# A change to a kernel

A Trainium2 kernel in Tile. Each change is traced through the code before it is run; then its result is given, and at the end why.

## The inputs

From the reference program:

~~~python
kernel_name = 'mk_gnn_ffn_d1_gnn_r16_7a6314'
~~~

The reference program's inputs, by name, type and shape:

~~~text
x: float32 [3125, 256]
src: int32 [103125]
dst: int32 [103125]
L0_gnn_W1: float32 [256, 256]
L0_gnn_b1: float32 [256]
L0_gnn_W2: float32 [256, 256]
L0_gnn_b2: float32 [256]
L0_gnn_prelu_a: float32 []
L0_ffn_gate_w: float32 [256, 8]
L0_ffn_gate_b: float32 [8]
L0_ffn_W1: float32 [8, 256, 512]
L0_ffn_b1: float32 [8, 512]
L0_ffn_W2: float32 [8, 512, 256]
L0_ffn_b2: float32 [8, 256]
~~~

## The kernel

This version passes the check below. Parts that the changes do not touch are left out, as marked.

~~~python
from contextlib import ExitStack
import concourse.bass as bass
import concourse.tile as tile
from concourse import mybir
from concourse.masks import make_identity
from concourse._compat import with_exitstack
F32 = mybir.dt.float32
FR = mybir.dt.float32r
BF = mybir.dt.bfloat16
F16 = mybir.dt.float16
I32 = mybir.dt.int32
AF = mybir.ActivationFunctionType
# ... lines 13 to 20 left out
NT = 25
# ... lines 22 to 54 left out
):
# ... lines 56 to 61 left out
    NT = -(-N // P)
# ... lines 63 to 75 left out
    keep = ctx.enter_context(tc.tile_pool(name="keep", bufs=1))
# ... lines 77 to 89 left out
    acc = keep.tile([P, NT, D + 1], F32, name="acc")
# ... lines 91 to 97 left out
    ps_a = scat.enter_context(tc.tile_pool(name="ps_a", bufs=2, space=bass.MemoryType.PSUM))
# ... lines 99 to 194 left out
    before = []
    for g in range(NG):
# ... lines 197 to 211 left out
        now = []
        for c in range(G):
# ... lines 214 to 220 left out
            for o in now:
# ... lines 222 to 228 left out
            now.append(d)
        before = now
# ... lines 231 to 235 left out
    with tc.tile_pool(name="ablk", bufs=2) as ap_, tc.tile_pool(name="cw_", bufs=2) as cwk, tc.tile_pool(
        name="at", bufs=4
    ) as atp, tc.tile_pool(name="ps_t", bufs=2, space=bass.MemoryType.PSUM) as ps_t, tc.tile_pool(
# ... lines 239 to 241 left out
    ) as ps_p:
        TG = 4
        groups = [list(range(a, min(a + TG, NT))) for a in range(0, NT, TG)]
        def conv(layer):
            wd = D + 1 if layer == 0 else D
            for h in range(NT):
# ... lines 248 to 256 left out
                def turned(g):
# ... lines 258 to 260 left out
                    at = atp.tile([P, TG, P], F32, name="at")
                    nc.scalar.copy(at[:, : len(g), :], pt[:, : len(g), :])
                    return at
                pe = ps_e.tile([P, D + 1], F32, name="pe")
                nxt = turned(groups[0])
                for i, g in enumerate(groups):
                    at = nxt
                    if i + 1 < len(groups):
                        nxt = turned(groups[i + 1])
                    for j, n in enumerate(g):
                        nc.tensor.matmul(
                            pe[:, :wd], at[:, j, :], xw[:, n, :wd], start=(n == 0), stop=(n == NT - 1)
# ... lines 273 to 279 left out
                for n in range(NT):
# ... lines 281 to 284 left out
                    if h == 0:
                        nc.vector.tensor_copy(acc[:, n, :wd], po[:, :wd])
                    else:
                        nc.vector.tensor_tensor(acc[:, n, :wd], po[:, :wd], acc[:, n, :wd], op=ALU.add)
        conv(0)
        nc.vector.tensor_scalar(inv_n, acc[:, :, D], 1.0, None, op0=ALU.max)
# ... lines 291 to 294 left out
        for t in range(NT):
            u = cwk.tile([P, D], F32, name="u")
            nc.vector.scalar_tensor_tensor(
                u, acc[:, t, :D], inv_n[:, t : t + 1], gb[0], op0=ALU.mult, op1=ALU.add
# ... lines 299 to 313 left out
    def prepare(ts):
# ... lines 315 to 317 left out
        for j, t in enumerate(ts):
# ... lines 319 to 321 left out
            nc.vector.scalar_tensor_tensor(
                u, acc[:, t, :D], inv_n[:, t : t + 1], gb[1], op0=ALU.mult, op1=ALU.add
# ... lines 324 to 327 left out
            nc.vector.tensor_tensor(acc[:, t, :D], xt, o, op=ALU.add)
            xf = wk.tile([P, D], F32, name="xf")
            layernorm(xf, acc[:, t, :D], wk)
# ... lines 331 to 359 left out
        for j, t in enumerate(ts):
# ... lines 361 to 366 left out
            nc.vector.tensor_tensor(acc[:, t, :D], pb, acc[:, t, :D], op=ALU.add)
        return xfT, cw
    def experts(ts, xfT, cw):
        n = len(ts)
        w = n * P
        for e in range(E):
# ... lines 373 to 382 left out
            for j, t in enumerate(ts):
                py = ps_y.tile([P, D], F32, name="py")
# ... lines 385 to 389 left out
                nc.vector.scalar_tensor_tensor(
                    acc[:, t, :D], py, cw[:, j, e : e + 1], acc[:, t, :D], op0=ALU.mult, op1=ALU.add
                )
        for t in ts:
            r = rows_of(t)
            nc.sync.dma_start(out[t * P : t * P + r, :], acc[0:r, t, :D])
    blocks = [list(range(a, min(a + TB, NT))) for a in range(0, NT, TB)]
    ready = prepare(blocks[0])
    for i, ts in enumerate(blocks):
        now = ready
        if i + 1 < len(blocks):
            ready = prepare(blocks[i + 1])
        experts(ts, *now)
# ... lines 403 to 407 left out
def _main(ctx, tc, nc, a, out, seen):
    def pool(name, bufs, side="left", **kw):
        return tc.tile_pool(name=name, bufs=bufs, side=side, **kw)
    def apart(now, before, why):
        for o in before:
            tc.declare_no_dep(now.ins, o.ins, reason=why)
        before.append(now)
# ... lines 415 to 517 left out
    def norm_b(c):
        xt = xts.pop(c)
# ... lines 520 to 634 left out
    def advance(k):
        while mms and k:
            if next(mms[0], 0) == 0:
                mms.pop(0)
            else:
                k -= 1
    for b in range(13):
# ... lines 642 to 659 left out
        build(b, k2s.pop(b), step)
# ... lines 661 to 706 left out
    def to_nodes(c, steps):
        c0, w = CH[c]
        acc = [ps_a.tile([P, 512], F32, name=f"acc{k}") for k in range(2)]
        pd = ps_p.tile([P, 512], F32, name="pd", tag="pp")
        for g in range(5):
            ab, ar = ready.pop(g) if c == 0 and g in ready else spread(c0, w, g)
# ... lines 713 to 715 left out
            for q in range(5):
                t = 5 * g + q
                m = P if t < 24 else NR
                for k in range(2):
                    for j in range(2):
                        nc.tensor.matmul(acc[k][:, 0:w], efH[0:m, t, j, k * P : k * P + P], ar[0:m, q, 0:w],
                                         start=(t == 0 and j == 0), stop=(t == NT - 1 and j == 1))
            nc.tensor.matmul(pd[:, 0:w], ones, dp[:, 0:w], start=(g == 0), stop=(g == 4))
            if steps:
                steps.pop(0)()
# ... lines 726 to 730 left out
        for k in range(2):
            gf = wk2.tile([P, 512], F32, name="gf")
            nc.vector.tensor_tensor(gf[:, 0:w], acc[k][:, 0:w], drow[:, 0:w], op=ALU.mult)
# ... lines 734 to 792 left out
    for b in range(13):
        k = 2 if b < 12 else 1
        c0, w = 256 * b, 128 * k
        acc = [ps_a.tile([P, 512], F32, name=f"acc{q}") for q in range(k)]
        for n0 in (0, 10, 20):
# ... lines 798 to 805 left out
            for q in range(k):
                m = P if k == 2 else NR
                for n in range(nn):
                    for j in range(2):
                        v = slice(0, D) if j == 0 else slice(D + 2, W)
                        nc.tensor.matmul(acc[q][0:m, 0:D], ar[:, n, q * P : q * P + m], xw2[:, n0 + n, v],
                                         start=(n0 + n + j == 0), stop=(n0 + n == NT - 1 and j == 1))
        for q in range(k):
            split_ef(2 * b + q, P if k == 2 else NR, acc[q][:, 0:D], None)
# ... lines 815 to 912 left out
    def store(early=False):
        while stores:
            o, i = stores.pop(0)
# ... lines 916 to 930 left out
    def finish1(b, accs):
        k, t, r = span(b)
        u = F[b][1][0:r, 0:k]
        for q in range(k):
            nc.vector.scalar_tensor_tensor(u[:, q], accs[q][0:r, 0:D], dinv[0:r, t + q : t + q + 1], u[:, q],
                                           op0=ALU.mult, op1=ALU.add)
            yield
        xf = gn.tile([P, 2, D], F32, name="xf", bufs=2)
        nc.scalar.activation(xf[0:r, 0:k], u, AF.Relu, scale=-1.0)
        F[b].append(xf)
    def finish2(b):
        k, t, r = span(b)
        xt, lb, xf = F[b]
        u, x2 = lb[0:r, 0:k], xt[0:r, 0:k]
        nc.vector.scalar_tensor_tensor(u, xf[0:r, 0:k], oma[0:r], u, op0=ALU.mult, op1=ALU.add)
        yield
        nc.vector.tensor_tensor(x2, u, x2, op=ALU.add)
        yield
        stores.append((rows_of(out, b), x2))
        st2 = gn.tile([P, 2, 6], F32, name="st2", bufs=2)
        mv2 = gn.tile([P, 2, 2], F32, name="mv2", bufs=2)
        for q in range(k):
            nc.vector.bn_stats(st2[0:r, q], x2[:, q])
            yield
        for q in range(k):
            nc.vector.bn_aggr(mv2[0:r, q], st2[0:r, q])
            yield
        F[b].append(mv2)
# ... lines 959 to 964 left out
    def finish3(b):
        k, t, r = span(b)
        xt, lb, xf, mv2, rs2 = F[b]
        nc.vector.reciprocal(rs2[0:r, 0:k], rs2[0:r, 0:k])
        yield
        for q in range(k):
            nc.vector.tensor_scalar(xf[0:r, q], xt[0:r, q], mv2[0:r, q, 0:1], rs2[0:r, q : q + 1],
                                    op0=ALU.subtract, op1=ALU.mult)
            yield
        stores.append((rows_of(lnd[:, 0:D], b), xf[0:r, 0:k]))
# ... lines 975 to 984 left out
    def finish4(b):
        k, t, r = span(b)
        xfT, pt = F[b]
        nc.vector.tensor_tensor(xfT[:, 1, 0:k, :, 0:r], pt[:, 0:k, :, 0:r], xfT[:, 0, 0:k, :, 0:r], op=ALU.subtract)
        yield
# ... lines 990 to 1000 left out
    def finish5(b):
        k, t, r = span(b)
        pg = F.pop(b)
        nc.vector.tensor_tensor(lgA[0:r, t : t + k], pg[0:r, 0:k], gateb[0:r, None].to_broadcast([r, k, E]), op=ALU.add)
        yield
# ... lines 1006 to 1075 left out
        pos = gw.tile([P, GT, 2], F32, name="pos")[:, 0:k]
        nc.vector.tensor_reduce(pos, mp, AX.X, ALU.add)
        yield 200
        si = gw.tile([P, GT, 2], I32, name="si")[:, 0:k]
        nc.vector.tensor_scalar(si, pos, 1.0 / P, -63.5 / P, op0=ALU.mult, op1=ALU.add)
        yield 100
        sf = sfA[:, i : i + k]
        nc.vector.tensor_copy(sf, si)
        yield 100
        nc.vector.scalar_tensor_tensor(p2A[:, i : i + k], sf[:, :, :, None].to_broadcast([P, k, 2, 2]), float(-P),
                                       pos[:, :, :, None].to_broadcast([P, k, 2, 2]), op0=ALU.mult, op1=ALU.add)
        yield 100
    sq2 = gc.tile([P, NT, 2, 2], F16, name="sq2")
    now = [0]
    def places(n, early):
        s0, s1 = (0, EARLY) if early else (EARLY, SLOTS)
        pc = ps_q.tile([P, E], F32, name="pc", tag="pp")
        nc.tensor.matmul(pc, oneb, base[-1][:, 0], start=True, stop=True)
        yield None
        f = gw.tile([P, 1, E], F32, name="f")
        fi = gw.tile([P, E], I32, name="fi")
        nc.vector.tensor_scalar(fi, pc, 1.0 / P, (-63.5 if early else 63.5) / P, op0=ALU.mult, op1=ALU.add)
        yield 80
        nc.vector.tensor_copy(f[:, 0], fi)
        yield 80
        if not early:
            nc.vector.tensor_tensor(f, f, used, op=ALU.subtract)
            yield 80
        le = gw.tile([P, E, E], F32, name="le")
        nc.vector.tensor_tensor(le, lo, f.to_broadcast([P, E, E]), op=ALU.mult)
        yield 130
        cend = gw.tile([P, 1, E], F32, name="cend")
        nc.vector.tensor_reduce(cend[:, 0, :], le, AX.X, ALU.add)
        yield 130
        S7, ns = E - 1, s1 - s0
        past = gw.tile([1, SLOTS - EARLY, S7], BF, name="past")[:, 0:ns]
        nc.vector.tensor_tensor(past, sl_f[:, 0:ns].to_broadcast([1, ns, S7]),
                                cend[0:1, :, 0:S7].to_broadcast([1, ns, S7]), op=ALU.is_ge)
        yield 7 * ns + 60
        se = gw.tile([1, SLOTS - EARLY], F32, name="se")[:, 0:ns]
        nc.vector.tensor_reduce(se, past, AX.X, ALU.add)
        yield 7 * ns + 60
        nc.vector.tensor_copy(tabs[:, s0:s1], se)
        nc.vector.tensor_tensor(cend, cend, f, op=ALU.subtract)
        yield 150
        if early:
            nc.vector.tensor_scalar(used, cend, -1.0, float(EARLY), op0=ALU.mult, op1=ALU.add)
            yield 80
            nc.vector.tensor_scalar(used, used, 0.0, None, op0=ALU.max)
            yield 80
            nc.vector.tensor_tensor(used, used, f, op=ALU.min)
            yield 80
        else:
            nc.vector.tensor_tensor(cend, cend, used, op=ALU.subtract)
            yield 80
        par = gw.tile([P, 2, E], BF, name="par")
        nc.vector.tensor_copy(par[:, 0], used[:, 0])
        nc.vector.tensor_copy(par[:, 1], cend[:, 0])
        yield 150
        ms = gw.tile([P, 2 * NT, 2], F32, name="ms")[:, 0 : 2 * n]
        for q0 in range(0, 2 * n, 26):
            k = min(26, 2 * n - q0)
            mp = big([k, 2, E], BF)
            mk = mkA[:, 0:n].rearrange("p t j e -> p (t j) e")[:, q0 : q0 + k, None]
            nc.vector.tensor_tensor(mp, mk.to_broadcast([P, k, 2, E]), par[:, None].to_broadcast([P, k, 2, E]),
                                    op=ALU.mult)
            yield 280
            nc.vector.tensor_reduce(ms[:, q0 : q0 + k], mp, AX.X, ALU.add)
            yield 480
        sf = sfA[:, 0:n].rearrange("p t j -> p (t j)")
        nc.vector.tensor_tensor(ms[:, :, 0], sf, ms[:, :, 0], op=ALU.is_ge if early else ALU.is_lt)
        yield 120
        nc.vector.scalar_tensor_tensor(ms[:, :, 0], ms[:, :, 0], 1000.0, sf, op0=ALU.mult, op1=ALU.add)
        yield 120
        nc.vector.tensor_tensor(sq2[:, 0:n].rearrange("p t j o -> p (t j) o"), ms[:, :, 0:1].to_broadcast([P, 2 * n, 2]),
                                ms[:, :, 1:2].to_broadcast([P, 2 * n, 2]), op=ALU.add)
        yield 150
        if early:
            pl = ps_t.tile([P, SLOTS], F32, name="pl", tag="pt4")
        else:
# ... lines 1156 to 1162 stand in the diff
                yield None
            sum_up()
            listing(m0, s0, s1, 2 * n)
            made.append((m0, now[0]))
            yield 750
        yield None
        sum_up()
        yield None
        listed(pl, s0, s1)
        yield 500
    CE = 5
    ohs = {}
    def listing(m0, s0, s1, last):
        m1 = min(m0 + CE, last)
        ns, m = s1 - s0, m1 - m0
        def pairs(ap, n):
            return ap.rearrange("p t j o -> p (t j) o")[:, m0:m1, None, :].to_broadcast([P, m, n // 2, 2])
        def io(n):
            return iof[:, 0:n].rearrange("p (a b) -> p a b", b=2)[:, None].to_broadcast([P, m, n // 2, 2])
        def split(ap):
            return ap.rearrange("p m (a b) -> p m a b", b=2)
        oP = big([CE, P], F16)[:, 0:m]
        nc.vector.tensor_tensor(split(oP), io(P), pairs(p2A, P), op=ALU.is_equal)
        oS = gw.tile([P, CE, SLOTS - EARLY], F16, name="oS", bufs=4)[:, 0:m, 0:ns]
        nc.vector.tensor_tensor(split(oS), io(ns), pairs(sq2, ns), op=ALU.is_equal)
        nc.vector.tensor_tensor(split(oS), split(oS), pairs(v2A, ns), op=ALU.mult)
        ohs[m0] = oP, oS, m, ns, last
    def listing_mm(m0, pl):
        oP, oS, m, ns, last = ohs.pop(m0)
        for q in range(m):
            nc.tensor.matmul(pl[:, 0:ns], oP[:, q], oS[:, q], start=(m0 + q == 0), stop=(m0 + q == last - 1))
    def listed(pl, s0, s1):
        ns = s1 - s0
        gt = gw.tile([P, SLOTS - EARLY], F32, name="lgt")[:, 0:ns]
        nc.vector.tensor_scalar(gt, pl[:, 0:ns], 0.0, None, op0=ALU.is_gt)
        eq = gw.tile([P, SLOTS - EARLY], F32, name="leq")[:, 0:ns]
        nc.vector.tensor_scalar(eq, pl[:, 0:ns], 0.0, None, op0=ALU.is_equal)
        nc.vector.scalar_tensor_tensor(gt, pl[:, 0:ns], float(MID), gt, op0=ALU.add, op1=ALU.subtract)
        nc.vector.tensor_copy(giA[:, s0:s1], gt)
        nc.vector.scalar_tensor_tensor(aiA[:, s0:s1], eq, float(N), gt, op0=ALU.mult, op1=ALU.add)
    def fetch_rows(s):
        xg = xg_pool.tile([P, D + E], F32, name="xg", bufs=XB)
        d = nc.gpsimd.indirect_dma_start(
            out=xg, out_offset=None, in_=lnd, in_offset=bass.IndirectOffsetOnAxis(ap=giA[:, s : s + 1], axis=0)
        )
        if s < EARLY:
            early_reads.append(d)
            for g in late_stores:
                tc.declare_no_dep(d.ins, g.ins, reason="the early tiles are of earlier tokens")
        rows[s] = xg
    rows, xTs, hbs, hTs = {}, {}, {}, {}
    parts = [(b, t0) for b in range(13) for t0 in (0, 9, 18)]
    abs_, ars = {}, {}
    def load(c):
        b, t0 = parts[c]
        tt = min(9, NT - t0)
        w = P * span(b)[0]
        ab = abp.tile([P, 2304], BF, name="ab2")[:, 0 : 9 * w].rearrange("p (n c) -> p n c", n=9)
        nc.sync.dma_start_transpose(ab[:, 0:tt, :], AT[256 * b : 256 * b + w, t0 * P : (t0 + tt) * P])
        abs_[c] = ab
    def convert(c):
        b, t0 = parts[c]
        tt = min(9, NT - t0)
        w = P * span(b)[0]
        ab = abs_.pop(c)
        ar = arp.tile([P, 2304], FR, name="ar2").rearrange("p (n c) -> p n c", n=9)
        h = tt if c >= 26 else (2 * tt + 1) // 3
        nc.scalar.copy(ar[:, 0:h, 0:w], ab[:, 0:h, :])
# ... lines 1231 to 1240 stand in the diff
                for j in range(2):
                    nc.tensor.matmul(acc[q][:, 0:D], ar[0:m, n, q * P : q * P + P], efH[0:m, t, j],
                                     start=(t + j == 0), stop=(t == NT - 1 and j == 1))
    ET = mybir.EngineType
    evs = {}
    def load_regs(s, n):
        _, v = nc.values_load_multi_w_load_instructions(
            tabs[0:1, s : s + n], engines=[ET.PE, ET.DVE], min_val=0, max_val=E - 1,
            skip_runtime_bounds_check_because="a count of at most E - 1 comparisons",
        )
        for q in range(n):
            evs[s + q] = v[q]
    def turn_x1(s):
        xg = rows[s]
        pt = ps_t.tile([P, 4, P], F32, name="pt4", tag="pt4")
        for j in range(2):
            nc.tensor.transpose(pt[:, j], xg[:, j * P : j * P + P], identf)
        xTs[s] = pt
    sched = ExitStack()
    sched.enter_context(tc.manual_schedule(engines={ET.PE, ET.DVE, ET.SP, ET.Activation}))
    for c in range(2):
        load(c)
    convert(0)
    load(2)
    convert(1)
    accs = {}
# ... lines 1267 to 1273 stand in the diff
        for s in range(0, EARLY, 8):
            load_regs(s, min(8, EARLY - s))
        for s in range(XB):
            fetch_rows(s)
        early_done.append(now[0]); print("EARLYDONE", now[0])
        yield "at", TX + 6
        yield from gates(16, 9)
        yield from places(NT, False)
    todo = work()
    wait = [0]
    left = [0]
    def pull(c, one=False):
        now[0] = c
        while c >= wait[0] and left[0] > 0:
            try:
                w = next(todo)
# ... lines 1290 to 1296 stand in the diff
                left[0] -= w + (0 if one else 80)
                if one:
                    break
        return True
    def mix(c, *gens):
        for g in gens:
            for _ in g:
                pull(c, True)
    TX = len(parts)
    for c, (b, t0) in enumerate(parts):
        u, j = divmod(c, 3)
        p1 = u - 1 if u >= 1 else None
        p2 = u - 2 if u >= 2 else None
        if j == 0:
            accs[b] = bank[2 * (u % 2) :][: span(b)[0]]
            before1(b)
        if c + 3 < len(parts):
            load(c + 3)
# ... lines 1315 to 1349 stand in the diff
            turn_x1(1)
    s2.close()
    efp.close()
    fp = ExitStack()
    fc = fp.enter_context(pool("fc", 1, "right", reuse_waits="tile"))
    fh = fp.enter_context(pool("fh", HB, "right", reuse_waits="tile"))
    fw = fp.enter_context(pool("fw", 2, "right", reuse_waits="tile"))
    W2 = fc.tile([P, E, 2, 4, D], FR, name="W2")
    b2c8 = fc.tile([P, E, D], F32, name="b2c8")
    def turn_x2(s):
        pt = xTs[s]
        xT = fw.tile([P, 2, 2, P], FR, name="xT")
        nc.scalar.copy(xT[:, 0], pt[:, 0:2])
        nc.vector.tensor_tensor(xT[:, 1], pt[:, 0:2], xT[:, 0], op=ALU.subtract)
        xTs[s] = xT
        nc.vector.tensor_copy(wcol[:, s : s + 1], rows.pop(s)[:, bass.ds(evs[s] + D, 1)])
        n = s + XB
        if n < (EARLY if s < EARLY else SLOTS):
            fetch_rows(n)
    def turn_x(s):
        turn_x1(s)
        turn_x2(s)
    def hidden(s, hb):
        e = evs[s]
        xT = xTs.pop(s)
        ph = bank[2 + s % 2]
        i = 0
        for k in range(2):
            for wj, xj in ((0, 0), (0, 1), (1, 0)):
                nc.tensor.matmul(ph, xT[:, xj, k], W1[:, bass.ds(e, 1), wj, k].rearrange("p a b -> p (a b)"),
                                 start=(i == 0), stop=(i == 5))
                i += 1
        nc.vector.tensor_tensor(hb, ph, b1c8[:, bass.ds(e, 1)].rearrange("p a b -> p (a b)"), op=ALU.add)
        hbs[s] = hb
    def gelu(s):
        nc.scalar.activation(hbs[s], hbs[s], AF.Gelu)
    def turn_h(s):
        hb = hbs.pop(s)
        pt = ps_t.tile([P, 4, P], F32, name="pt4", tag="pt4")
        for j in range(4):
            nc.tensor.transpose(pt[:, j], hb[:, j * P : j * P + P], identf)
        hT = fl.tile([P, 2, 4, P], FR, name="hT")
        nc.scalar.copy(hT[:, 0], pt)
        nc.vector.tensor_tensor(hT[:, 1], pt, hT[:, 0], op=ALU.subtract)
        hTs[s] = hT
    def result(s):
        hT = hTs.pop(s)
        e = evs.pop(s)
        py = bank[s % 2][:, 0:D]
        i = 0
        for k in range(4):
            for wj, xj in ((0, 0), (0, 1), (1, 0)):
                nc.tensor.matmul(py, hT[:, xj, k], W2[:, bass.ds(e, 1), wj, k].rearrange("p a b -> p (a b)"),
                                 start=(i == 0), stop=(i == 11))
                i += 1
        yo = fl.tile([P, D], F32, name="yo", bufs=3)
        nc.vector.tensor_tensor(yo, py, b2c8[:, bass.ds(e, 1)].rearrange("p a b -> p (a b)"), op=ALU.add)
        nc.scalar.activation(yo, yo, AF.Copy, scale=wcol[:, s : s + 1])
        nc.gpsimd.indirect_dma_start(
            out=out, out_offset=bass.IndirectOffsetOnAxis(ap=aiA[:, s : s + 1], axis=0), in_=yo, in_offset=None,
            compute_op=ALU.add, bounds_check=N - 1, oob_is_err=False,
        )
    turn_x2(0)
    turn_x2(1)
    mix(TX, finish1(12, accs.pop(12)))
    def early(s):
        hidden(s, fh.tile([P, H], F32, name="hb"))
        turn_x(s + 2)
        for e in (0, 1, 2) if s == 0 else (s + 2,):
            if e < E:
                load_w(W2, a["ffn_W2"], slice(e, e + 1), nc.sync)
        store()
        if s == E - 1:
            nc.sync.dma_start(b2c8, bcast(a["ffn_b2"], E * D).rearrange("p (e h) -> p e h", e=E))
    more = {
        0: lambda s: turn(11),
        1: lambda s: (mix(s, finish4(11)), mix(s, finish2(12))),
        2: lambda s: (logits(11), root(12), mix(s, finish5(11)), mix(s, finish3(12))),
        3: lambda s: turn(12),
        4: lambda s: mix(s, finish4(12)),
        5: lambda s: (logits(12), mix(s, finish5(12))),
    }
    for s in range(HB):
        early(s)
        left[0] = 500
        if s in more:
            more[s](TX + s)
        pull(TX + s)
# ... lines 1438 to 1451 left out
    def some(i):
        for _ in range(3):
            if late is None and not pull(TX + HB + i, True):
# ... lines 1455 to 1457 left out
    for i in range(0, SLOTS + 1):
        known = EARLY if late is None or i < late + 2 else SLOTS
        left[0] = BX
# ... lines 1461 to 1486 left out
        if late is not None and i == late + 1:
            while turned < max(EARLY, nxt + 2):
# ... lines 1489 to 1550 left out
~~~

## The check

Each version is built for the chip and then run in the instruction-level simulator with its race detector on. The run must end, and the outputs must be finite and agree with the reference within bounds. A version can fail by a data race, a semaphore race, a deadlock, NaN or inf, wrong values, a read of memory that it has not written, or a refusal by the build. The simulator fills memory that was never written with NaN and refuses most reads of bytes that still belong to an earlier tile. Tile gives a tile its slot at its first write; tiles of one tag take their slots in the order in which the code first writes them, while other ready work may be reordered; a deadlock over slots is found when the kernel is built. The race detector takes semaphore waits and drains, with what follows from them, as order. Queue order serves between TensorE's matmuls and transposes, except in the row-tile case below; on another engine it does not order a compute instruction's write after an earlier compute instruction's read, whatever the distance. It also counts as data races, when nothing orders them, two engines on one PSUM bank and 32-partition quadrant, reads included; two matmuls from different row tiles of one tiling mode into one bank and quadrant; and two Pool instructions in which different Q7 cores both read or both write the same 16 partitions, the cores being counted from each operand's start partition. A wait on an engine's compute instruction covers its earlier compute instructions. Most reads of SBUF or PSUM bytes last written under another tensor's name are refused, padding included.

## Change 1, to the kernel above

~~~diff
--- before.py
+++ after.py
@@ -1156,7 +1156,7 @@
             pl = ps_q.tile([P, SLOTS], F32, name="pl", tag="pp")
         made = []
         def sum_up():
-            while made and made[0][1] < now[0]:
+            while made and made[0][1] <= now[0] - 0.5:
                 listing_mm(made.pop(0)[0], pl)
         for m0 in range(0, 2 * n, CE):
             if len(made) == 4:
@@ -1231,10 +1231,12 @@
         if h < tt:
             nc.vector.tensor_copy(ar[:, h:tt, 0:w], ab[:, h:tt, :])
         ars[c] = ar
-    def products(c, acc):
+    def products(c, acc, between):
         b, t0 = parts[c]
         ar = ars.pop(c)
         for q in range(span(b)[0]):
+            if q:
+                between()
             for n in range(min(9, NT - t0)):
                 t = t0 + n
                 m = P if t < 24 else NR
@@ -1267,7 +1269,7 @@
     BUD = (2700, 2700, 2700)
     early_done = []
     def work():
-        for i, k, at in ((0, 8, 17), (8, 4, 23), (12, 4, 29)):
+        for i, k, at in ((0, 8, 17.5), (8, 4, 23.5), (12, 4, 29.5)):
             yield "at", at
             yield from gates(i, k)
         yield from places(16, True)
@@ -1290,7 +1292,7 @@
             except StopIteration:
                 return False
             if w is None:
-                wait[0] = c + 1
+                wait[0] = c + 0.5
             elif type(w) is tuple:
                 wait[0] = max(wait[0], w[1])
             else:
@@ -1315,35 +1317,36 @@
         store(c <= 32)
         if c + 2 < len(parts):
             convert(c + 2)
-        products(c, accs[b])
-        left[0] = BUD[j] if c < 29 else 6000
+        left[0] = 1500
+        products(c, accs[b], lambda: pull(c))
+        left[0] = 2000 if c < 29 else 2500
         if j == 0:
             if p2 is not None:
                 turn(p2)
             if p1 is not None:
-                mix(c, finish1(p1, accs.pop(p1)))
+                mix(c + 0.5, finish1(p1, accs.pop(p1)))
             if u < 8:
                 load_w(W1, a["ffn_W1"], slice(u, u + 1), nc.scalar)
             if u == 8:
                 nc.scalar.dma_start(b1c8, bcast(a["ffn_b1"], E * H).rearrange("p (e h) -> p e h", e=E))
         if j == 1:
             if p2 is not None:
-                mix(c, finish4(p2))
+                mix(c + 0.5, finish4(p2))
                 logits(p2)
             if p1 is not None:
-                mix(c, finish2(p1))
+                mix(c + 0.5, finish2(p1))
         if j == 2:
             before2(b)
             if p1 is not None:
                 root(p1)
             if p2 is not None:
-                mix(c, finish5(p2))
+                mix(c + 0.5, finish5(p2))
             if 1 <= u < 9:
                 split_w(W1, u - 1, nc.gpsimd)
-            pull(c)
+            pull(c + 0.5)
             if p1 is not None:
-                mix(c, finish3(p1))
-        pull(c)
+                mix(c + 0.5, finish3(p1))
+        pull(c + 0.5)
         if c == 37:
             assert early_done, (c, early_done)
             turn_x1(0)
~~~

### Trace

1. The hunks in order.
- `sum_up`: the flush test goes from `made[0][1] < now[0]` to `made[0][1] <= now[0] - 0.5`. It touches the `oP`/`oS` tiles (`oS` has `bufs=4`) and the PSUM tile `pl`.
- `products`: a callback runs between the q=0 and q=1 groups. It touches the PE queue order and the banks of `accs[b]`.
- `work`: the three start marks go to 17.5, 23.5 and 29.5. They gate reads of `lgA`.
- `pull`: a `None` yield now waits for `c + 0.5`.
- Main loop: `left` is 1500 before `products`, then 2000 or 2500. All later pulls use `c + 0.5`. This moves when `places`, `load_regs` and `fetch_rows` are emitted, against the assert at c == 37.

2. Clock values. For part c, the callback sets `now[0] = c`, and everything after `products` sets it to `c + 0.5`. The sequence is 0, 0.5, 1, 1.5 and so on, exact in binary floating point. The last in the loop is 38.5, and then `mix(TX, ...)` gives 39. A `None` at 30 sets `wait` to 30.5, which is met in the same part. A `None` at 30.5 sets 31, met by the next callback, or by 31.5 if there is no callback.

3. Can `sum_up` leave chunks behind, so that a fifth `oS` is written while four are live? `made` holds times no later than the `now` at which `if len(made) == 4:` yields `None`. Resumption has `now >= c + 0.5`, so every entry satisfies `<= now - 0.5` and all four pop. For 2n = 32 the chunks start at 0, 5, ..., 30, seven in all. `sum_up()` runs before each chunk, and whenever four are held a `None` comes first, so that it flushes them. The trailing `yield None` and `sum_up()` then flush the rest before `listed(pl, s0, s1)`. The start flag falls on m0 + q = 0 and stop on 31, in order. Without the 0.5 change in `wait`, nothing here would differ. For 2n = 50 (late), ten chunks are listed, with `len(made)` never above 4. `oS` stays within its four slots.

4. Late phase. `some(i)` calls `pull(TX + HB + i, True)` with whole numbers, so `wait = c + 0.5` is met first at c + 1, as `c + 1` was, and `made <= now - 0.5` on whole numbers equals `made < now`. The printed late calls behave as before. The calls `mix(s, finish4(11))` use a small s, so `c >= wait[0]` is false and only `now[0]` is overwritten. The next effective pull sets it again before `next(todo)`.

5. Do the gates now read `lgA` before it is written? `gates(0, 8)` needs tiles 0 to 7, blocks 0 to 3. `finish5(3)` runs at u = 5, j = 2, c = 17. The callback at c = 17 gives 17 < 17.5, so it does not start. `mix(17.5, finish5(3))` first runs the `tensor_tensor` into `lgA`, yields, and only then pulls. Tiles 8 to 11 end with block 5, at c = 23. Tiles 12 to 15 end with block 7, at c = 29. Both marks hold in the same way. With marks of 17, 23 and 29 the new callback would have started too soon, and the half closes exactly that. `gates(16, 9)` waits for TX + 6, and block 12's `finish5` is at s = 5.

6. PE interleaving. The callback can emit `listing_mm`, the `pc` matmul, gate matmuls or register loads after the q = 0 matmuls of a part. The accumulation group of `acc[0]` is then still open across parts (stop only at t = NT - 1). Does a new `start=True` clear its bits? The Trainium skill's PSUM page limits the clearing by a first matmul to the 2 KiB bank of its output and the written quadrants. `pc` and `pl` are tiles of `ps_q` or `ps_t`, while `accs[b]` are entries of `bank`. Pool tiles in PSUM are padded to a bank, so no bank is shared. Matmuls also start and complete in program order on that engine, by the TensorE page. The groups survive.

7. Could the manual order on PE and DVE give a cycle? Each inserted reader follows its writer in emission order: `listing` (DVE) precedes its `listing_mm` by half a step, and `pc` is written before the `None` and read after it. Dependencies on data therefore point backward. Slots are the other source. Early `pl` takes a `pt4` slot from the first `listing_mm` to `listed`. `turn(p2)` takes a PSUM tile from j = 0 to `finish4` at j = 1, but its body, and so the pool, is left out. `pg` from `logits` lives from j = 1 to `finish5` at j = 2. That the pulls now also fall inside `products` adds no tile to the live set: `work` is one generator, and the earlier version already pulled after `logits` and after `turn`. The buffer counts of `ps_t` and `ps_q` are left out, so the sum cannot be formed.
At c = 37, `turn_x1(0)` and `turn_x1(1)` take two `pt4` tiles. These come after `finish4(10)` in that part and after the assert that early `pl` is finished.

8. Does the assert at c == 37 still hold with the smaller budget? Budget: 2500 at 29.5. Parts 30 to 35 belong to blocks 10 and 11 with two columns of tiles, 1500 + 2500 each, 24000. Parts 36 and 37 belong to block 12, where the 13-block loops above use one column, so the callback is never called and each gives 2500, 5000 in all. The sum is about 31500.
Cost of `places(16, True)`, with EARLY taken as about 24 (its value is left out): 80 + 80 + 130 + 130 + 2·228 + 150 + 240 + 150 + 2·760 + 390 = 3326, and seven chunks of 750 = 5250, and 500. With 80 for each of some 28 yields this is about 11300.
`gates(12, 4)` shows 500 on its last lines; the rest is left out, plausibly one or two thousand more. That makes about 14000.

9. Waits also cost budget. `places` has four `None`s here (after `pc`, once four chunks are held, and two at the end), and gates perhaps a couple. Each forfeits at most the rest of a half step, 2500, so six lose at most 15000, and 14000 + 15000 stays below 31500. In addition a step is taken whenever `left > 0`, so the last one overshoots. In time, six waits are three parts instead of six. Completion lands around part 33 to 35. The assert is expected to hold, with margin. Earlier gates have six parts of 3500 each between marks.

10. Fetch timing. `fetch_rows` for the early slots may now come a part or two earlier or later. The rows of blocks up to 7 reach `stores` by `finish3(7)` at c = 26 and are stored at c = 27, before any possible fetch past 29.5. `declare_no_dep` covers only `late_stores`; `store(c <= 32)` turns late from c = 33, when block 9 is next (`finish3(9)` is at c = 32). Those rows are not gathered by the early slots. Other dependencies stay tracked.

11. `left[0] = 1500` and `pull(c)` at c = 0: `todo` exists already, yields `("at", 17.5)`, and `type(w) is tuple` sets the wait. The lambda is called within its own iteration, so c is right. No new tile, shape or operand appears.

12. Weighing: the riskiest change is the callback inside `products`, which could have read `lgA` early; the mark `(0, 8, 17.5)` closes it. Next is the assert at part 37, covered by the budget sum, though EARLY and part of `gates` are not printed. Unprinted PSUM buffer counts leave a small slot risk. The forecast is a pass.

Verdict before the run: it passes the check (chance of passing: 85 in 100).

### Result

The version passed the check.

## Why change 1 passed

A near version read memory that it had not written, or went out of bounds:

~~~text
RuntimeError: Attempt to read data for sbuf tensor lgA_7488 (id: 618) accessed memory that's potentially conflicting with
  - gf_5818 (line 732, 
~~~

From that version to this one:

~~~diff
--- before.py
+++ after.py
@@ -1270,5 +1270,5 @@
     early_done = []
     def work():
-        for i, k, at in ((0, 8, 17), (8, 4, 23), (12, 4, 29)):
+        for i, k, at in ((0, 8, 17.5), (8, 4, 23.5), (12, 4, 29.5)):
             yield "at", at
             yield from gates(i, k)
~~~

The easiest place to break was the start of `gates(0, 8)`. The new callback `lambda: pull(c)` sits inside `products`, so `work` can resume at `now = 17`, before the rest of part 17 is emitted. `lgA` for tiles 6 and 7 is written by `finish5(3)`, which comes later in part 17 (u = 5, j = 2).

The near version has the mark 17. Its callback satisfies `c >= wait[0]`, so the gates are emitted first, in a manual schedule. The message names a read of `lgA_7488` whose bytes conflict with `gf_5818`: an earlier tile's bytes, not yet overwritten by `lgA`. The message does not name the tile; 6 or 7 is likely.

With 17.5 the callback at 17 falls short. `mix(17.5, finish5(3))` emits its `tensor_tensor` into `lgA` before its first `yield`, and only then pulls. Marks 23.5 and 29.5 do the same for blocks 5 and 7.

The deciding rule, that most reads of bytes last written under another tensor's name are refused, comes from the check, and the message shows it for this read. That a reader must be emitted after its writer here comes from the code. The other half-step edits stay consistent: a chunk is summed at least half a step after its listing.

On a chip. No chip run of this version is shown, and a pass in the simulator leaves that open.

The trace in hindsight. Step 5 decided it, and named the near version's fault in advance. Step 4 gives a wrong reason: the lambdas are called as `more[s](TX + s)`, so the `s` in `mix(s, finish4(11))` is not small; `c >= wait[0]` is false there because `work` has by then yielded `"at", TX + 6` and these calls reach at most TX + 5, so its conclusion stands. Step 8's "some 28 yields" is off: `places(16, True)` has 26 costed yields (18, seven of 750, one of 500), so with EARLY at 24 the cost is 9076 + 2080 = 11156; the assert's margin is hardly touched. The other sums recount: 31500, 3326, and parts 17, 23 and 29. Steps 7, 8 and 9 rested on left-out lines: PSUM buffer counts, EARLY, `span`, the rest of `gates`. The result settles that the slots suffice and the assert holds, not the guessed completion part.

To carry over. When a work generator gains an earlier resume point inside a loop body under a manual schedule, compare each start mark with the point in that same iteration where its last input is emitted.
